# A change to a kernel

A Trainium2 kernel in raw Bass. Each change is traced through the code before it is run; then its result is given, and at the end why.

## The inputs

From the reference program:

~~~python
kernel_name = 'mk_dlrm_tower_d1_rec_r8_937e51'
~~~

The reference program's inputs, by name, type and shape:

~~~text
r_dense_features: float32 [512, 128]
ids: int32 [512, 26]
tbl_0: float32 [1250, 128]
tbl_1: float32 [1000, 128]
tbl_2: float32 [1250, 128]
tbl_3: float32 [125000, 128]
tbl_4: float32 [12500, 128]
tbl_5: float32 [1250, 128]
tbl_6: float32 [1000, 128]
tbl_7: float32 [1000, 128]
tbl_8: float32 [12500, 128]
tbl_9: float32 [12500, 128]
tbl_10: float32 [1000, 128]
tbl_11: float32 [1250, 128]
tbl_12: float32 [12500, 128]
tbl_13: float32 [1000, 128]
tbl_14: float32 [12500, 128]
tbl_15: float32 [1000, 128]
tbl_16: float32 [1000, 128]
tbl_17: float32 [1250, 128]
tbl_18: float32 [12500, 128]
tbl_19: float32 [12500, 128]
tbl_20: float32 [1250, 128]
tbl_21: float32 [1000, 128]
tbl_22: float32 [1000, 128]
tbl_23: float32 [12500, 128]
tbl_24: float32 [1000, 128]
tbl_25: float32 [1000, 128]
W_top1: float32 [607, 512]
b_top1: float32 [512]
W_top2: float32 [512, 256]
b_top2: float32 [256]
W_top3: float32 [256, 1]
~~~

## The kernel

This version passes the check below.

~~~python
from contextlib import ExitStack
import numpy as np
import concourse.bass as bass
from concourse import mybir
ALU = mybir.AluOpType
ACT = mybir.ActivationFunctionType
F32 = mybir.dt.float32
F32R = mybir.dt.float32r
I32 = mybir.dt.int32
U32 = mybir.dt.uint32
P = 128
BATCH, DIM, TABLES = 512, 128, 26
TILES = BATCH // P
FEATURES = TABLES + 1
H1, H2 = 512, 256
ROWS = [1250, 1000, 1250, 125000, 12500, 1250, 1000, 1000, 12500, 12500, 1000, 1250, 12500,
        1000, 12500, 1000, 1000, 1250, 12500, 12500, 1250, 1000, 1000, 12500, 1000, 1000]
ONEHOT = [1, 6, 7, 10, 13, 15, 16, 21]
GATHERED = [t for t in range(TABLES) if t not in ONEHOT]
NOH, NG = len(ONEHOT), len(GATHERED)
CHUNKS = 8
OH_P = ROWS[ONEHOT[0]] // CHUNKS
PARTS = 2
SLOT_FEATURE = [0] + [1 + t for t in ONEHOT] + [1 + t for t in GATHERED]
SLOTS = 32
REACH = FEATURES // 2
VECTORS = REACH + 1
QUADS = P // 4
UNITS = [(0, 12, 0), (12, 8, 1), (20, 12, 0)]
REGION_BANKS = [3, 2]
BLOCKS = 4
CLASSES = -(-VECTORS // BLOCKS)
SCALAR_MOVES = (2, 3)
GROUP = 4
GROUPS = [list(range(g, min(g + GROUP, NG))) for g in range(0, NG, GROUP)]
LANDED_BEFORE_NEXT = (1, 3)
RING = 3
WARM_UP = 24
HALVES = 2
def class_vectors(k):
    return min(BLOCKS, VECTORS - BLOCKS * k)
def block_partitions(r):
    return 32 * sum(class_vectors(k) > r for k in range(CLASSES))
def plan_steps():
    groups = [("group", t, g) for t in range(TILES) for g in range(len(GROUPS))]
    steps = [("offset", 0), ("prep", 0, 0), ("prep", 0, 1), ("offset", 1), ("prep", 1, 0), ("prep", 1, 1)]
    for i in range(NOH):
        ahead = [("offset", i + 2), ("prep", i + 2, 0), ("prep", i + 2, 1)] if i + 2 < NOH else []
        steps += ahead[0:2] + [("onehot", i)] + ahead[2:3]
        if i == 0:
            steps.append(("dense",))
        elif i <= 6:
            steps.append(groups.pop(0))
    def take(t, n):
        out = [x for x in groups[:n] if x[1] <= t]
        del groups[:len(out)]
        return out
    def layers(t):
        return [("layer1", t, 0), ("layer1", t, 1), ("layer2", t)]
    for t in range(TILES):
        mine = take(t, len(GROUPS))
        before = layers(t - 1) if t else []
        steps += mine + before[0:1] + [("gram", t, 0), ("gram", t, 1)] + (before[1:2] or take(t + 1, 1))
        steps += [("gram", t, 2)] + take(t + 1, 1) + (before[2:3] or take(t + 1, 2)) + take(t + 1, 1)
    return steps + layers(TILES - 1)
STEPS = plan_steps()
def plan_ring():
    number, emptied_by = {}, {}
    for s in STEPS:
        if s[0] not in ("offset", "prep", "gram"):
            number[s] = len(number)
            emptied_by[s] = "scalar"
            if s[0] == "layer2" or (s[0] == "layer1" and s[2] == 1) or (s[0] == "group" and s[1] and s[2] % 2):
                emptied_by[s] = "vector"
    return number, emptied_by
USE, EMPTIED_BY = plan_ring()
USES = sorted(USE, key=USE.get)
def emptied(engine, last_use):
    return sum(EMPTIED_BY[s] == engine for s in USES[:last_use + 1])
def build(nc, dense, ids_cols, ids_rows, tables, w_pairs, w_dense_a, w_dense_b, b1, w2, b2, w3, out):
    ctx = ExitStack()
    with ctx:
        def sb(name, shape, dt=F32):
            return ctx.enter_context(nc.sbuf_tensor(name, shape, dt))
        def sem(name):
            return ctx.enter_context(nc.semaphore(name))
        idx = sb("idx", [P, TILES * TABLES], I32)
        ids_bc = sb("ids_bc", [P, 4, BATCH], I32)
        row = sb("row", [P, 1])
        minus_row = sb("minus_row", [P, 1])
        ident = sb("ident", [P, P])
        dense_sb = sb("dense_sb", [P, TILES, DIM])
        gath = sb("gath", [P, 2, NG, DIM])
        xT = sb("xT", [P, TILES, QUADS, 4, SLOTS])
        table = sb("table", [P, 3, CHUNKS * DIM])
        parts = sb("parts", [P, 2, PARTS, CHUNKS * DIM], F32R)
        offset = sb("offset", [P, 3, BATCH])
        onehot = sb("onehot", [P, 2, CHUNKS, BATCH], F32R)
        overlaid = sb("overlaid", [P, REACH], I32)
        stage = sb("stage", [P, 2, 4, VECTORS, QUADS])
        pairs = sb("pairs", [P, 2, BLOCKS, P])
        wp = sb("wp", [P, BLOCKS, H1])
        wd = sb("wd", [P, 3, H1])
        denseT = sb("denseT", [P, BATCH])
        b1_sb = sb("b1_sb", [P, H1 // P])
        w2_sb = sb("w2_sb", [P, H1 // P, H2])
        b2_bc = sb("b2_bc", [P, H2])
        w3_bc = sb("w3_bc", [P, H2])
        h1T = sb("h1T", [P, 2, H1 // P, P])
        h2 = sb("h2", [P, H2])
        h2w = sb("h2w", [P, H2])
        y = sb("y", [P, TILES])
        bank = [ctx.enter_context(nc.psum_tensor(f"bank{i}", [P, 512], F32)) for i in range(RING)]
        gram = [ctx.enter_context(nc.psum_tensor(f"gram{i}", [P, 4 * banks, P], F32))
                for i, banks in enumerate(REGION_BANKS)]
        idx_loaded = sem("idx_loaded")
        ids_loaded = [sem(f"ids_loaded{i}") for i in range(NOH)]
        table_loaded = [sem(f"table_loaded{i}") for i in range(NOH)]
        dense_loaded = sem("dense_loaded")
        wd_loaded = sem("wd_loaded")
        wp_loaded = sem("wp_loaded")
        b1_loaded = sem("b1_loaded")
        w2_loaded = sem("w2_loaded")
        b2_loaded = sem("b2_loaded")
        w3_loaded = sem("w3_loaded")
        rows_in = [[sem(f"rows_in{p}_{g}") for g in range(len(GROUPS))] for p in range(2)]
        ident_zeroed = sem("ident_zeroed")
        ident_ready = sem("ident_ready")
        row_ready = sem("row_ready")
        minus_row_ready = sem("minus_row_ready")
        pads_zeroed = sem("pads_zeroed")
        wd_summed = sem("wd_summed")
        offset_ready = sem("offset_ready")
        onehots_ready = sem("onehots_ready")
        high_ready = sem("high_ready")
        parts_ready = sem("parts_ready")
        half_used = sem("half_used")
        bank_full = sem("bank_full")
        freed = {"scalar": sem("freed_by_scalar"), "vector": sem("freed_by_vector")}
        gram_full = sem("gram_full")
        base_copied = sem("base_copied")
        mask_filled = sem("mask_filled")
        mask_ready = sem("mask_ready")
        staged = sem("staged")
        moved = {"scalar": sem("moved_by_scalar"), "vector": sem("moved_by_vector")}
        denseT_copied = sem("denseT_copied")
        h2_biased = sem("h2_biased")
        y_ready = sem("y_ready")
        y_stored = sem("y_stored")
        block = ctx.enter_context(nc.Block())
        @block.sync
        def _(sp):
            sp.dma_start(idx[:], ids_cols).then_inc(idx_loaded, 16)
            def load_ids(i):
                if i >= 4:
                    sp.wait_ge(offset_ready, i - 3)
                sp.dma_start(ids_bc[0:OH_P, i % 4, :], ids_rows[i:i + 1, :].broadcast_to([OH_P, BATCH])
                             ).then_inc(ids_loaded[i], 16)
            def load_table(i):
                if i >= 3:
                    sp.wait_ge(parts_ready, HALVES * (i - 2))
                sp.dma_start(table[0:OH_P, i % 3, :],
                             tables[ONEHOT[i]].rearrange("(p c) d -> p (c d)", c=CHUNKS)
                             ).then_inc(table_loaded[i], 16)
            load_table(0)
            load_table(1)
            load_ids(1)
            load_table(2)
            load_ids(2)
            sp.dma_start(dense_sb[:], dense).then_inc(dense_loaded, 16)
            sp.dma_start(wd[:, 0, :], w_dense_a).then_inc(wd_loaded, 16)
            sp.dma_start(wd[:, 1, :], w_dense_b).then_inc(wd_loaded, 16)
            full = sum(block_partitions(r) == P for r in range(BLOCKS))
            last = block_partitions(BLOCKS - 1)
            sp.dma_start(wp[:, 0:full, :], w_pairs[:, 0:full, :]).then_inc(wp_loaded, 16)
            sp.dma_start(wp[0:last, full:BLOCKS, :], w_pairs[0:last, full:BLOCKS, :]).then_inc(wp_loaded, 16)
            for i in range(3, NOH):
                load_ids(i)
                load_table(i)
            sp.dma_start(b1_sb[:], b1).then_inc(b1_loaded, 16)
            sp.dma_start(w2_sb[:], w2).then_inc(w2_loaded, 16)
            sp.dma_start(b2_bc[:], b2.broadcast_to([P, H2])).then_inc(b2_loaded, 16)
            sp.dma_start(w3_bc[:], w3.broadcast_to([P, H2])).then_inc(w3_loaded, 16)
            for t in range(TILES):
                sp.wait_ge(y_ready, t + 1)
                sp.dma_start(out[t * P:(t + 1) * P, :], y[:, t:t + 1]).then_inc(y_stored, 16)
            sp.wait_ge(y_stored, 16 * TILES)
        @block.gpsimd
        def _(pool):
            nc.gpsimd.iota(row[:], [[0, 1]], base=0, channel_multiplier=CHUNKS,
                           allow_small_or_imprecise_dtypes=True).then_inc(row_ready, 1)
            nc.gpsimd.memset(ident[:], 0.0).then_inc(ident_zeroed, 1)
            pool.wait_ge(ident_zeroed, 1)
            nc.gpsimd.affine_select(out=ident[:], in_=ident[:], compare_op=ALU.not_equal, fill=1.0, base=0,
                                    pattern=[[-1, P]], channel_multiplier=1).then_inc(ident_ready, 1)
            for j in range(4):
                mask = overlaid[32 * j:32 * j + 32, :]
                nc.gpsimd.memset(mask, 1).then_inc(mask_filled, 1)
                pool.wait_ge(mask_filled, 3 * j + 1)
                nc.gpsimd.affine_select(out=mask, in_=mask, compare_op=ALU.is_gt, fill=0.0, base=0,
                                        pattern=[[-1, REACH]], channel_multiplier=1).then_inc(mask_filled, 1)
                pool.wait_ge(mask_filled, 3 * j + 2)
                nc.gpsimd.affine_select(out=mask, in_=mask, compare_op=ALU.is_ge, fill=0.0, base=REACH,
                                        pattern=[[1, REACH]], channel_multiplier=-1).then_inc(mask_filled, 1)
                pool.wait_ge(mask_filled, 3 * j + 3)
                pool.sem_inc(mask_ready, 1)
            pool.wait_ge(idx_loaded, 16)
            for t in range(TILES):
                for g, group in enumerate(GROUPS):
                    if t >= 2:
                        pool.wait_ge(bank_full, USE[("group", t - 2, g)] + 1)
                    for s in group:
                        nc.gpsimd.indirect_dma_start(
                            gath[:, t % 2, s, :], None, tables[GATHERED[s]],
                            bass.IndirectOffsetOnAxis(
                                idx[:, t * TABLES + GATHERED[s]:t * TABLES + GATHERED[s] + 1].bitcast(U32), 0),
                        ).then_inc(rows_in[t % 2][g], 16)
                    if g in LANDED_BEFORE_NEXT:
                        pool.wait_ge(rows_in[t % 2][g], 16 * len(group) * (t // 2 + 1))
        def unit_columns(s, first, n):
            _, t, u = s
            first_quad, quads, region = UNITS[u]
            return (stage[:, t % 2, :, 0:n, first_quad:first_quad + quads],
                    gram[region][:, 0:quads, 0:4 * FEATURES].rearrange("p q (j c) -> p j c q", j=4)[:, :, first:first + n, :])
        def moves(t, classes):
            for k in classes:
                for j in range(4):
                    n = class_vectors(k)
                    yield (pairs[32 * k:32 * k + 32, t % 2, 0:n, QUADS * j:QUADS * j + QUADS],
                           stage[32 * j:32 * j + 32, t % 2, j, BLOCKS * k:BLOCKS * k + n, :])
        def feature_bank(s):
            src = bank[USE[s] % RING]
            if s[0] == "dense":
                return (xT[:, :, :, :, 0].rearrange("p t q j -> p t j q"),
                        src[:].rearrange("p (t j q) -> p t j q", t=TILES, j=4))
            if s[0] == "onehot":
                return (xT[:, :, :, :, 1 + s[1]].rearrange("p t q j -> p t j q"),
                        src[:].rearrange("p (t j q) -> p t j q", t=TILES, j=4))
            _, t, g = s
            s0, n = 1 + NOH + GROUPS[g][0], len(GROUPS[g])
            return (xT[:, t, :, :, s0:s0 + n].rearrange("p q j s -> p s j q"),
                    src[:, 0:n * P].rearrange("p (s j q) -> p s j q", s=n, j=4))
        def hidden(s):
            _, t, half = s
            for n in range(H1 // P // HALVES):
                c = half * (H1 // P // HALVES) + n
                yield h1T[:, t % 2, c, :], bank[USE[s] % RING][:, n * P:(n + 1) * P], b1_sb[:, c:c + 1]
        @block.scalar
        def _(act):
            act.dma_start(ids_bc[0:OH_P, 0, :], ids_rows[0:1, :].broadcast_to([OH_P, BATCH])
                          ).then_inc(ids_loaded[0], 16)
            act.wait_ge(row_ready, 1)
            nc.scalar.activation(minus_row[:], row[:], ACT.Identity, scale=-1.0).then_inc(minus_row_ready, 1)
            act.wait_ge(minus_row_ready, 1)
            for s in STEPS:
                if s in USE and EMPTIED_BY[s] == "scalar":
                    act.wait_ge(bank_full, USE[s] + 1)
                if s[0] == "offset":
                    i = s[1]
                    act.wait_ge(ids_loaded[i], 16)
                    if i >= 3:
                        act.wait_ge(onehots_ready, HALVES * (i - 2))
                    nc.scalar.activation(offset[0:OH_P, i % 3, :], ids_bc[0:OH_P, i % 4, :], ACT.Identity,
                                         bias=minus_row[0:OH_P, :]).then_inc(offset_ready, 1)
                elif s[0] == "prep":
                    _, i, half = s
                    act.wait_ge(table_loaded[i], 16)
                    if i >= 2:
                        if half == 0:
                            act.wait_ge(half_used, i - 1)
                        else:
                            act.wait_ge(bank_full, USE[("onehot", i - 2)] + 1)
                    c = slice(half * CHUNKS * DIM // HALVES, (half + 1) * CHUNKS * DIM // HALVES)
                    nc.scalar.copy(parts[0:OH_P, i % 2, 0, c], table[0:OH_P, i % 3, c]).then_inc(high_ready, 1)
                elif s[0] == "gram":
                    n = len(UNITS) * s[1] + s[2]
                    act.wait_ge(gram_full, n + 1)
                    t, u = s[1:]
                    if t >= 2 and u == 0:
                        act.wait_ge(moved["vector"], t - 1)
                    dst, src = unit_columns(s, REACH, VECTORS)
                    nc.scalar.copy(dst, src).then_inc(base_copied, 1)
                    if u == len(UNITS) - 1:
                        if t >= 2:
                            act.wait_ge(bank_full, USE[("layer1", t - 2, 1)] + 1)
                        act.wait_ge(staged, n + 1)
                        for dst, src in moves(t, SCALAR_MOVES):
                            last = nc.scalar.copy(dst, src)
                        last.then_inc(moved["scalar"], 1)
                elif s[0] == "layer1" and EMPTIED_BY[s] == "scalar":
                    if s == ("layer1", 0, 0):
                        act.wait_ge(b1_loaded, 16)
                    if s[1] >= 2:
                        act.wait_ge(bank_full, USE[("layer2", s[1] - 2)] + 1)
                    for dst, src, bias in hidden(s):
                        last = nc.scalar.activation(dst, src, ACT.Relu, bias=bias)
                    last.then_inc(freed["scalar"], 1)
                elif s in USE and EMPTIED_BY[s] == "scalar":
                    if s[0] == "dense":
                        nc.scalar.copy(denseT[:], bank[USE[s] % RING][:]).then_inc(denseT_copied, 1)
                    dst, src = feature_bank(s)
                    nc.scalar.copy(dst, src).then_inc(freed["scalar"], 1)
        @block.vector
        def _(dve):
            nc.vector.memset(xT[:, :, :, :, FEATURES:SLOTS], 0.0).then_inc(pads_zeroed, 1)
            for s in STEPS:
                if s in USE and EMPTIED_BY[s] == "vector":
                    dve.wait_ge(bank_full, USE[s] + 1)
                if s[0] == "prep":
                    _, i, half = s
                    b = i % 2
                    if half == 0:
                        dve.wait_ge(offset_ready, i + 1)
                    if i >= 2:
                        if half == 0:
                            dve.wait_ge(half_used, i - 1)
                        else:
                            dve.wait_ge(bank_full, USE[("onehot", i - 2)] + 1)
                    for c in range(half * CHUNKS // HALVES, (half + 1) * CHUNKS // HALVES):
                        last = nc.vector.tensor_scalar(onehot[0:OH_P, b, c, :], offset[0:OH_P, i % 3, :], float(c),
                                                       None, ALU.is_equal)
                    last.then_inc(onehots_ready, 1)
                    dve.wait_ge(high_ready, HALVES * i + half + 1)
                    c = slice(half * CHUNKS * DIM // HALVES, (half + 1) * CHUNKS * DIM // HALVES)
                    nc.vector.tensor_tensor(parts[0:OH_P, b, 1, c], table[0:OH_P, i % 3, c],
                                            parts[0:OH_P, b, 0, c].bitcast(F32), ALU.subtract
                                            ).then_inc(parts_ready, 1)
                elif s[0] == "gram":
                    n = len(UNITS) * s[1] + s[2]
                    if n == 0:
                        dve.wait_ge(mask_ready, 4)
                    t, u = s[1:]
                    dve.wait_ge(base_copied, n + 1)
                    dst, src = unit_columns(s, 0, REACH)
                    mask = overlaid[:].unsqueeze(1).unsqueeze(3).broadcast_to([P, 4, REACH, UNITS[u][1]])
                    nc.vector.copy_predicated(dst, mask, src).then_inc(staged, 1)
                    if u == len(UNITS) - 1:
                        if t >= 2:
                            dve.wait_ge(bank_full, USE[("layer1", t - 2, 1)] + 1)
                        dve.wait_ge(staged, n + 1)
                        for dst, src in moves(t, [k for k in range(CLASSES) if k not in SCALAR_MOVES]):
                            last = nc.vector.tensor_copy(dst, src)
                        last.then_inc(moved["vector"], 1)
                elif s[0] == "layer1" and EMPTIED_BY[s] == "vector":
                    if s == ("layer1", 0, 1):
                        dve.wait_ge(b1_loaded, 16)
                    if s[1] >= 2:
                        dve.wait_ge(bank_full, USE[("layer2", s[1] - 2)] + 1)
                    for dst, src, bias in hidden(s):
                        last = nc.vector.tensor_scalar(dst, src, bias, 0.0, ALU.add, ALU.max)
                    last.then_inc(freed["vector"], 1)
                elif s[0] == "layer2":
                    t = s[1]
                    if t == 0:
                        dve.wait_ge(b2_loaded, 16)
                        dve.wait_ge(w3_loaded, 16)
                    else:
                        dve.wait_ge(y_ready, t)
                    nc.vector.tensor_tensor(h2[:], bank[USE[s] % RING][:, 0:H2], b2_bc[:], ALU.add
                                            ).then_inc(freed["vector"], 1)
                    dve.wait_ge(freed["vector"], emptied("vector", USE[s]))
                    nc.vector.scalar_tensor_tensor(out=h2w[:], in0=h2[:], scalar=0.0, in1=w3_bc[:], op0=ALU.max,
                                                   op1=ALU.mult, accum_out=y[:, t:t + 1]).then_inc(y_ready, 1)
                elif s in USE and EMPTIED_BY[s] == "vector":
                    dst, src = feature_bank(s)
                    nc.vector.tensor_copy(dst, src).then_inc(freed["vector"], 1)
                if s == ("dense",):
                    dve.wait_ge(wd_loaded, 32)
                    nc.vector.tensor_tensor(wd[:, 2, :], wd[:, 0, :], wd[:, 1, :], ALU.add).then_inc(wd_summed, 1)
        @block.tensor
        def _(pe):
            def wait_emptied(last_use):
                for engine in freed:
                    if emptied(engine, last_use):
                        pe.wait_ge(freed[engine], emptied(engine, last_use))
            pe.wait_ge(ident_ready, 1)
            for _ in range(WARM_UP):
                nc.tensor.transpose(bank[0][:, 0:P], ident[:], ident[:])
            for s in STEPS:
                if s in USE:
                    dst = bank[USE[s] % RING]
                    if USE[s] >= RING:
                        wait_emptied(USE[s] - RING)
                if s[0] == "dense":
                    pe.wait_ge(dense_loaded, 16)
                    for t in range(TILES):
                        last = nc.tensor.transpose(dst[:, t * P:(t + 1) * P], dense_sb[:, t, :], ident[:])
                    last.then_inc(bank_full, 1)
                elif s[0] == "onehot":
                    i = s[1]
                    for c in range(CHUNKS):
                        if c % (CHUNKS // HALVES) == 0:
                            half = HALVES * i + c // (CHUNKS // HALVES)
                            pe.wait_ge(onehots_ready, half + 1)
                            pe.wait_ge(parts_ready, half + 1)
                        for part in range(PARTS):
                            last = nc.tensor.matmul(dst[:], parts[0:OH_P, i % 2, part, c * DIM:(c + 1) * DIM],
                                                    onehot[0:OH_P, i % 2, c, :],
                                                    start=(c == 0 and part == 0),
                                                    stop=(c == CHUNKS - 1 and part == PARTS - 1))
                        if c == CHUNKS // HALVES - 1:
                            last.then_inc(half_used, 1)
                    last.then_inc(bank_full, 1)
                elif s[0] == "group":
                    _, t, g = s
                    pe.wait_ge(rows_in[t % 2][g], 16 * len(GROUPS[g]) * (t // 2 + 1))
                    for n, slot in enumerate(GROUPS[g]):
                        last = nc.tensor.transpose(dst[:, n * P:(n + 1) * P], gath[:, t % 2, slot, :], ident[:])
                    last.then_inc(bank_full, 1)
                elif s[0] == "gram":
                    _, t, u = s
                    n = len(UNITS) * t + u
                    if n == 0:
                        pe.wait_ge(pads_zeroed, 1)
                    if u == 0:
                        wait_emptied(max(USE[x] for x in USE if x[0] in ("dense", "onehot") or
                                         (x[0] == "group" and x[1] == t)))
                    first_quad, quads, region = UNITS[u]
                    earlier = [m for m in range(n) if UNITS[m % len(UNITS)][2] == region]
                    if earlier:
                        pe.wait_ge(staged, earlier[-1] + 1)
                    for q in range(quads):
                        quad = xT[:, t, first_quad + q, :, :]
                        last = nc.tensor.matmul(gram[region][:, q, 0:4 * FEATURES], quad, quad[:, :, 0:FEATURES],
                                                start=True, stop=True)
                    last.then_inc(gram_full, 1)
                elif s[0] == "layer1":
                    _, t, half = s
                    if t == 0:
                        pe.wait_ge(wd_summed, 1)
                        pe.wait_ge(denseT_copied, 1)
                        pe.wait_ge(wp_loaded, 32)
                    for engine in moved:
                        pe.wait_ge(moved[engine], t + 1)
                    for n in range(H1 // P // HALVES):
                        h = slice((half * (H1 // P // HALVES) + n) * P, (half * (H1 // P // HALVES) + n + 1) * P)
                        to = dst[:, n * P:(n + 1) * P]
                        nc.tensor.matmul(to, wd[:, 2, h], denseT[:, t * P:(t + 1) * P], start=True, stop=False)
                        for r in range(BLOCKS):
                            k = block_partitions(r)
                            last = nc.tensor.matmul(to, wp[0:k, r, h], pairs[0:k, t % 2, r, :],
                                                    start=False, stop=(r == BLOCKS - 1))
                    last.then_inc(bank_full, 1)
                elif s[0] == "layer2":
                    t = s[1]
                    if t == 0:
                        pe.wait_ge(w2_loaded, 16)
                    for c in range(H1 // P):
                        if c % (H1 // P // HALVES) == 0:
                            half = ("layer1", t, c // (H1 // P // HALVES))
                            pe.wait_ge(freed[EMPTIED_BY[half]], emptied(EMPTIED_BY[half], USE[half]))
                        last = nc.tensor.matmul(dst[:, 0:H2], h1T[:, t % 2, c, :], w2_sb[:, c, :],
                                                start=(c == 0), stop=(c == H1 // P - 1))
                    last.then_inc(bank_full, 1)
def pair_rows():
    first = np.cumsum([0] + [FEATURES - 1 - f for f in range(FEATURES - 1)])
    rows = np.full((P, BLOCKS), -1)
    for m in range(VECTORS):
        for slot in range(FEATURES):
            column = m if m < slot <= m + REACH and m < REACH else m + REACH
            if (slot - column) % FEATURES in range(1, REACH + 1):
                lo, hi = sorted((SLOT_FEATURE[slot], SLOT_FEATURE[column]))
                rows[32 * (m // BLOCKS) + slot, m % BLOCKS] = DIM + first[lo] + hi - lo - 1
    assert sorted(rows[rows >= 0]) == list(range(DIM, DIM + FEATURES * REACH))
    return rows
def kernel(**inputs):
    import concourse.bacc as bacc
    from concourse.bass_utils import run_bass_kernel_spmd
    w1 = np.asarray(inputs["W_top1"])
    ids = np.asarray(inputs["ids"])
    rows = pair_rows()
    w_pairs = np.zeros((P, BLOCKS, H1), w1.dtype)
    w_pairs[rows >= 0] = w1[rows[rows >= 0]]
    arrays = {
        "dense": np.asarray(inputs["r_dense_features"]).reshape(TILES, P, DIM).transpose(1, 0, 2),
        "ids_cols": ids.reshape(TILES, P, TABLES).transpose(1, 0, 2).reshape(P, TILES * TABLES),
        "ids_rows": ids.T[ONEHOT],
        **{f"tbl_{t}": np.asarray(inputs[f"tbl_{t}"]) for t in range(TABLES)},
        "w_pairs": w_pairs,
        "w_dense_a": w1[:DIM],
        "w_dense_b": w1[-DIM:],
        "b1": np.asarray(inputs["b_top1"]).reshape(H1 // P, P).T,
        "w2": np.asarray(inputs["W_top2"]).reshape(H1 // P, P, H2).transpose(1, 0, 2),
        "b2": np.asarray(inputs["b_top2"]).reshape(1, H2),
        "w3": np.asarray(inputs["W_top3"]).reshape(1, H2),
    }
    arrays = {f"in_{k}": np.ascontiguousarray(v) for k, v in arrays.items()}
    nc = bacc.Bacc("TRN2", target_bir_lowering=False, num_devices=1)
    aps = {k[3:]: nc.dram_tensor(k, v.shape, mybir.dt.from_np(v.dtype), kind="ExternalInput").ap()
           for k, v in arrays.items()}
    out = nc.dram_tensor("out", (BATCH, 1), F32, kind="ExternalOutput").ap()
    build(nc, aps["dense"], aps["ids_cols"], aps["ids_rows"], [aps[f"tbl_{t}"] for t in range(TABLES)],
          aps["w_pairs"], aps["w_dense_a"], aps["w_dense_b"], aps["b1"], aps["w2"], aps["b2"], aps["w3"], out)
    return run_bass_kernel_spmd(nc, [arrays], core_ids=[0]).results[0]["out"]
~~~

## The check

Each version is built for the chip and then run in the instruction-level simulator with its race detector on. The run must end, and the outputs must be finite and agree with the reference within bounds. A version can fail by a data race, a semaphore race, a deadlock, NaN or inf, wrong values, a read of memory that it has not written, or a refusal by the build. The simulator fills memory that was never written with NaN and refuses most reads of bytes that still belong to an earlier tile.

## Change 1, to the kernel above

~~~diff
--- before.py
+++ after.py
@@ -15,26 +15,27 @@
 H1, H2 = 512, 256
 ROWS = [1250, 1000, 1250, 125000, 12500, 1250, 1000, 1000, 12500, 12500, 1000, 1250, 12500,
         1000, 12500, 1000, 1000, 1250, 12500, 12500, 1250, 1000, 1000, 12500, 1000, 1000]
-ONEHOT = [1, 6, 7, 10, 13, 15, 16, 21]
+ONEHOT = [1, 6, 7, 10, 13, 15, 16, 21, 22, 24, 25]
 GATHERED = [t for t in range(TABLES) if t not in ONEHOT]
 NOH, NG = len(ONEHOT), len(GATHERED)
 CHUNKS = 8
-OH_P = ROWS[ONEHOT[0]] // CHUNKS
+PADDED_ROWS = P * CHUNKS
 PARTS = 2
 SLOT_FEATURE = [0] + [1 + t for t in ONEHOT] + [1 + t for t in GATHERED]
 SLOTS = 32
 REACH = FEATURES // 2
 VECTORS = REACH + 1
 QUADS = P // 4
-UNITS = [(0, 12, 0), (12, 8, 1), (20, 12, 0)]
-REGION_BANKS = [3, 2]
+UNITS = [(0, 8, 0), (8, 8, 1), (16, 8, 0), (24, 8, 1)]
+REGION_BANKS = [2, 2]
 BLOCKS = 4
 CLASSES = -(-VECTORS // BLOCKS)
 SCALAR_MOVES = (2, 3)
 GROUP = 4
 GROUPS = [list(range(g, min(g + GROUP, NG))) for g in range(0, NG, GROUP)]
-LANDED_BEFORE_NEXT = (1, 3)
-RING = 3
+RING = 4
+GROUP_BEHIND = {1: 1, 3: 1, 4: 1, 6: 1, 7: 1, 9: 1, 10: 1}
+LANDED_BEFORE_NEXT = (0, 1, 2, 3)
 WARM_UP = 24
 HALVES = 2
 def class_vectors(k):
@@ -43,34 +44,39 @@
     return 32 * sum(class_vectors(k) > r for k in range(CLASSES))
 def plan_steps():
     groups = [("group", t, g) for t in range(TILES) for g in range(len(GROUPS))]
-    steps = [("offset", 0), ("prep", 0, 0), ("prep", 0, 1), ("offset", 1), ("prep", 1, 0), ("prep", 1, 1)]
-    for i in range(NOH):
-        ahead = [("offset", i + 2), ("prep", i + 2, 0), ("prep", i + 2, 1)] if i + 2 < NOH else []
-        steps += ahead[0:2] + [("onehot", i)] + ahead[2:3]
-        if i == 0:
-            steps.append(("dense",))
-        elif i <= 6:
-            steps.append(groups.pop(0))
     def take(t, n):
         out = [x for x in groups[:n] if x[1] <= t]
         del groups[:len(out)]
         return out
+    def ahead(i):
+        if i >= NOH:
+            return [], []
+        return [("bcast", i), ("offset", i), ("prep", i, 0)], [("prep", i, 1)]
+    steps = []
+    for i in range(2):
+        steps += ahead(i)[0] + ahead(i)[1]
+    for i in range(NOH):
+        first, second = ahead(i + 2)
+        steps += first + [("onehot", i)] + second
+        if i == 0:
+            steps.append(("dense",))
+        steps += take(TILES, GROUP_BEHIND.get(i, 0))
     def layers(t):
         return [("layer1", t, 0), ("layer1", t, 1), ("layer2", t)]
     for t in range(TILES):
-        mine = take(t, len(GROUPS))
+        steps += take(t, len(GROUPS))
         before = layers(t - 1) if t else []
-        steps += mine + before[0:1] + [("gram", t, 0), ("gram", t, 1)] + (before[1:2] or take(t + 1, 1))
-        steps += [("gram", t, 2)] + take(t + 1, 1) + (before[2:3] or take(t + 1, 2)) + take(t + 1, 1)
+        steps += [("gram", t, 0), ("gram", t, 1)] + take(t + 1, 1 if t == 0 else 0) + before[0:2]
+        steps += [("gram", t, 2), ("gram", t, 3)] + before[2:3]
     return steps + layers(TILES - 1)
 STEPS = plan_steps()
 def plan_ring():
     number, emptied_by = {}, {}
     for s in STEPS:
-        if s[0] not in ("offset", "prep", "gram"):
+        if s[0] not in ("bcast", "offset", "prep", "gram"):
             number[s] = len(number)
             emptied_by[s] = "scalar"
-            if s[0] == "layer2" or (s[0] == "layer1" and s[2] == 1) or (s[0] == "group" and s[1] and s[2] % 2):
+            if s[0] == "layer2" or (s[0] == "layer1" and s[2] == 1) or (s[0] == "group" and s[1] > 1 and s[2] % 2):
                 emptied_by[s] = "vector"
     return number, emptied_by
 USE, EMPTIED_BY = plan_ring()
@@ -85,8 +91,9 @@
         def sem(name):
             return ctx.enter_context(nc.semaphore(name))
         idx = sb("idx", [P, TILES * TABLES], I32)
-        ids_bc = sb("ids_bc", [P, 4, BATCH], I32)
-        row = sb("row", [P, 1])
+        ids_in = sb("ids_in", [NOH, BATCH], I32)
+        ids_r = sb("ids_r", [NOH, BATCH], F32R)
+        pick = sb("pick", [NOH, NOH], F32R)
         minus_row = sb("minus_row", [P, 1])
         ident = sb("ident", [P, P])
         dense_sb = sb("dense_sb", [P, TILES, DIM])
@@ -114,7 +121,10 @@
         gram = [ctx.enter_context(nc.psum_tensor(f"gram{i}", [P, 4 * banks, P], F32))
                 for i, banks in enumerate(REGION_BANKS)]
         idx_loaded = sem("idx_loaded")
-        ids_loaded = [sem(f"ids_loaded{i}") for i in range(NOH)]
+        ids_loaded = sem("ids_loaded")
+        ids_rounded = sem("ids_rounded")
+        pick_ready = sem("pick_ready")
+        bcast_full = sem("bcast_full")
         table_loaded = [sem(f"table_loaded{i}") for i in range(NOH)]
         dense_loaded = sem("dense_loaded")
         wd_loaded = sem("wd_loaded")
@@ -126,7 +136,6 @@
         rows_in = [[sem(f"rows_in{p}_{g}") for g in range(len(GROUPS))] for p in range(2)]
         ident_zeroed = sem("ident_zeroed")
         ident_ready = sem("ident_ready")
-        row_ready = sem("row_ready")
         minus_row_ready = sem("minus_row_ready")
         pads_zeroed = sem("pads_zeroed")
         wd_summed = sem("wd_summed")
@@ -151,32 +160,23 @@
         @block.sync
         def _(sp):
             sp.dma_start(idx[:], ids_cols).then_inc(idx_loaded, 16)
-            def load_ids(i):
-                if i >= 4:
-                    sp.wait_ge(offset_ready, i - 3)
-                sp.dma_start(ids_bc[0:OH_P, i % 4, :], ids_rows[i:i + 1, :].broadcast_to([OH_P, BATCH])
-                             ).then_inc(ids_loaded[i], 16)
             def load_table(i):
                 if i >= 3:
                     sp.wait_ge(parts_ready, HALVES * (i - 2))
-                sp.dma_start(table[0:OH_P, i % 3, :],
-                             tables[ONEHOT[i]].rearrange("(p c) d -> p (c d)", c=CHUNKS)
+                sp.dma_start(table[:, i % 3, :], tables[ONEHOT[i]].rearrange("(p c) d -> p (c d)", c=CHUNKS)
                              ).then_inc(table_loaded[i], 16)
             load_table(0)
             load_table(1)
-            load_ids(1)
+            sp.dma_start(dense_sb[:], dense).then_inc(dense_loaded, 16)
             load_table(2)
-            load_ids(2)
-            sp.dma_start(dense_sb[:], dense).then_inc(dense_loaded, 16)
             sp.dma_start(wd[:, 0, :], w_dense_a).then_inc(wd_loaded, 16)
             sp.dma_start(wd[:, 1, :], w_dense_b).then_inc(wd_loaded, 16)
+            for i in range(3, NOH):
+                load_table(i)
             full = sum(block_partitions(r) == P for r in range(BLOCKS))
             last = block_partitions(BLOCKS - 1)
             sp.dma_start(wp[:, 0:full, :], w_pairs[:, 0:full, :]).then_inc(wp_loaded, 16)
             sp.dma_start(wp[0:last, full:BLOCKS, :], w_pairs[0:last, full:BLOCKS, :]).then_inc(wp_loaded, 16)
-            for i in range(3, NOH):
-                load_ids(i)
-                load_table(i)
             sp.dma_start(b1_sb[:], b1).then_inc(b1_loaded, 16)
             sp.dma_start(w2_sb[:], w2).then_inc(w2_loaded, 16)
             sp.dma_start(b2_bc[:], b2.broadcast_to([P, H2])).then_inc(b2_loaded, 16)
@@ -187,13 +187,13 @@
             sp.wait_ge(y_stored, 16 * TILES)
         @block.gpsimd
         def _(pool):
-            nc.gpsimd.iota(row[:], [[0, 1]], base=0, channel_multiplier=CHUNKS,
-                           allow_small_or_imprecise_dtypes=True).then_inc(row_ready, 1)
             nc.gpsimd.memset(ident[:], 0.0).then_inc(ident_zeroed, 1)
             pool.wait_ge(ident_zeroed, 1)
             nc.gpsimd.affine_select(out=ident[:], in_=ident[:], compare_op=ALU.not_equal, fill=1.0, base=0,
                                     pattern=[[-1, P]], channel_multiplier=1).then_inc(ident_ready, 1)
-            for j in range(4):
+            nc.gpsimd.iota(minus_row[:], [[0, 1]], base=0, channel_multiplier=-CHUNKS,
+                           allow_small_or_imprecise_dtypes=True).then_inc(minus_row_ready, 1)
+            def build_mask(j):
                 mask = overlaid[32 * j:32 * j + 32, :]
                 nc.gpsimd.memset(mask, 1).then_inc(mask_filled, 1)
                 pool.wait_ge(mask_filled, 3 * j + 1)
@@ -215,6 +215,8 @@
                             bass.IndirectOffsetOnAxis(
                                 idx[:, t * TABLES + GATHERED[s]:t * TABLES + GATHERED[s] + 1].bitcast(U32), 0),
                         ).then_inc(rows_in[t % 2][g], 16)
+                    if t == 0:
+                        build_mask(g)
                     if g in LANDED_BEFORE_NEXT:
                         pool.wait_ge(rows_in[t % 2][g], 16 * len(group) * (t // 2 + 1))
         def unit_columns(s, first, n):
@@ -222,6 +224,8 @@
             first_quad, quads, region = UNITS[u]
             return (stage[:, t % 2, :, 0:n, first_quad:first_quad + quads],
                     gram[region][:, 0:quads, 0:4 * FEATURES].rearrange("p q (j c) -> p j c q", j=4)[:, :, first:first + n, :])
+        def bcast_bank(i):
+            return gram[i % 2][:, 0:BATCH // P, :].rearrange("p a b -> p (a b)")
         def moves(t, classes):
             for k in classes:
                 for j in range(4):
@@ -247,21 +251,22 @@
                 yield h1T[:, t % 2, c, :], bank[USE[s] % RING][:, n * P:(n + 1) * P], b1_sb[:, c:c + 1]
         @block.scalar
         def _(act):
-            act.dma_start(ids_bc[0:OH_P, 0, :], ids_rows[0:1, :].broadcast_to([OH_P, BATCH])
-                          ).then_inc(ids_loaded[0], 16)
-            act.wait_ge(row_ready, 1)
-            nc.scalar.activation(minus_row[:], row[:], ACT.Identity, scale=-1.0).then_inc(minus_row_ready, 1)
+            act.dma_start(ids_in[:], ids_rows).then_inc(ids_loaded, 16)
+            act.wait_ge(ident_ready, 1)
+            nc.scalar.copy(pick[:], ident[0:NOH, 0:NOH]).then_inc(pick_ready, 1)
+            act.wait_ge(ids_loaded, 16)
+            nc.scalar.copy(ids_r[:], ids_in[:]).then_inc(ids_rounded, 1)
             act.wait_ge(minus_row_ready, 1)
             for s in STEPS:
                 if s in USE and EMPTIED_BY[s] == "scalar":
                     act.wait_ge(bank_full, USE[s] + 1)
                 if s[0] == "offset":
                     i = s[1]
-                    act.wait_ge(ids_loaded[i], 16)
+                    act.wait_ge(bcast_full, i + 1)
                     if i >= 3:
                         act.wait_ge(onehots_ready, HALVES * (i - 2))
-                    nc.scalar.activation(offset[0:OH_P, i % 3, :], ids_bc[0:OH_P, i % 4, :], ACT.Identity,
-                                         bias=minus_row[0:OH_P, :]).then_inc(offset_ready, 1)
+                    nc.scalar.activation(offset[:, i % 3, :], bcast_bank(i), ACT.Identity,
+                                         bias=minus_row[:]).then_inc(offset_ready, 1)
                 elif s[0] == "prep":
                     _, i, half = s
                     act.wait_ge(table_loaded[i], 16)
@@ -271,7 +276,7 @@
                         else:
                             act.wait_ge(bank_full, USE[("onehot", i - 2)] + 1)
                     c = slice(half * CHUNKS * DIM // HALVES, (half + 1) * CHUNKS * DIM // HALVES)
-                    nc.scalar.copy(parts[0:OH_P, i % 2, 0, c], table[0:OH_P, i % 3, c]).then_inc(high_ready, 1)
+                    nc.scalar.copy(parts[:, i % 2, 0, c], table[:, i % 3, c]).then_inc(high_ready, 1)
                 elif s[0] == "gram":
                     n = len(UNITS) * s[1] + s[2]
                     act.wait_ge(gram_full, n + 1)
@@ -317,13 +322,13 @@
                         else:
                             dve.wait_ge(bank_full, USE[("onehot", i - 2)] + 1)
                     for c in range(half * CHUNKS // HALVES, (half + 1) * CHUNKS // HALVES):
-                        last = nc.vector.tensor_scalar(onehot[0:OH_P, b, c, :], offset[0:OH_P, i % 3, :], float(c),
+                        last = nc.vector.tensor_scalar(onehot[:, b, c, :], offset[:, i % 3, :], float(c),
                                                        None, ALU.is_equal)
                     last.then_inc(onehots_ready, 1)
                     dve.wait_ge(high_ready, HALVES * i + half + 1)
                     c = slice(half * CHUNKS * DIM // HALVES, (half + 1) * CHUNKS * DIM // HALVES)
-                    nc.vector.tensor_tensor(parts[0:OH_P, b, 1, c], table[0:OH_P, i % 3, c],
-                                            parts[0:OH_P, b, 0, c].bitcast(F32), ALU.subtract
+                    nc.vector.tensor_tensor(parts[:, b, 1, c], table[:, i % 3, c],
+                                            parts[:, b, 0, c].bitcast(F32), ALU.subtract
                                             ).then_inc(parts_ready, 1)
                 elif s[0] == "gram":
                     n = len(UNITS) * s[1] + s[2]
@@ -381,6 +386,15 @@
                     dst = bank[USE[s] % RING]
                     if USE[s] >= RING:
                         wait_emptied(USE[s] - RING)
+                if s[0] == "bcast":
+                    i = s[1]
+                    if i == 0:
+                        pe.wait_ge(pick_ready, 1)
+                        pe.wait_ge(ids_rounded, 1)
+                    if i >= 2:
+                        pe.wait_ge(offset_ready, i - 1)
+                    nc.tensor.matmul(bcast_bank(i), pick[:, i:i + 1].broadcast_to([NOH, P]), ids_r[:],
+                                     start=True, stop=True).then_inc(bcast_full, 1)
                 if s[0] == "dense":
                     pe.wait_ge(dense_loaded, 16)
                     for t in range(TILES):
@@ -394,8 +408,8 @@
                             pe.wait_ge(onehots_ready, half + 1)
                             pe.wait_ge(parts_ready, half + 1)
                         for part in range(PARTS):
-                            last = nc.tensor.matmul(dst[:], parts[0:OH_P, i % 2, part, c * DIM:(c + 1) * DIM],
-                                                    onehot[0:OH_P, i % 2, c, :],
+                            last = nc.tensor.matmul(dst[:], parts[:, i % 2, part, c * DIM:(c + 1) * DIM],
+                                                    onehot[:, i % 2, c, :],
                                                     start=(c == 0 and part == 0),
                                                     stop=(c == CHUNKS - 1 and part == PARTS - 1))
                         if c == CHUNKS // HALVES - 1:
@@ -412,6 +426,7 @@
                     n = len(UNITS) * t + u
                     if n == 0:
                         pe.wait_ge(pads_zeroed, 1)
+                        pe.wait_ge(offset_ready, NOH)
                     if u == 0:
                         wait_emptied(max(USE[x] for x in USE if x[0] in ("dense", "onehot") or
                                          (x[0] == "group" and x[1] == t)))
@@ -475,7 +490,8 @@
         "dense": np.asarray(inputs["r_dense_features"]).reshape(TILES, P, DIM).transpose(1, 0, 2),
         "ids_cols": ids.reshape(TILES, P, TABLES).transpose(1, 0, 2).reshape(P, TILES * TABLES),
         "ids_rows": ids.T[ONEHOT],
-        **{f"tbl_{t}": np.asarray(inputs[f"tbl_{t}"]) for t in range(TABLES)},
+        **{f"tbl_{t}": np.asarray(inputs[f"tbl_{t}"]) for t in GATHERED},
+        **{f"tbl_{t}": np.pad(np.asarray(inputs[f"tbl_{t}"]), ((0, PADDED_ROWS - ROWS[t]), (0, 0))) for t in ONEHOT},
         "w_pairs": w_pairs,
         "w_dense_a": w1[:DIM],
         "w_dense_b": w1[-DIM:],
~~~

### Trace

1. Diff in order.
   - Constants: `ONEHOT` grows to 11, so NOH=11 and NG=15. `PADDED_ROWS`=1024, four `UNITS` of 8 quads, `REGION_BANKS` [2, 2], `RING` 4, `GROUP_BEHIND`, `LANDED_BEFORE_NEXT` all four groups.
   - `plan_steps`: new "bcast" steps and a new order. `plan_ring` excludes bcast and moves tile 1 groups to scalar.
   - Buffers: `ids_bc` and `row` go; `ids_in`, `ids_r` and `pick` come. Semaphores: `ids_loaded` (single), `ids_rounded`, `pick_ready`, `bcast_full`; `row_ready` goes.
   - Sync: no `load_ids`; full 128-partition table loads, now before `wp`.
   - Gpsimd: iota writes `minus_row` directly; masks are built between gathers.
   - `bcast_bank(i)` lies in `gram[i % 2]`. Scalar: loads ids, rounds, reads the offset from PSUM.
   - Vector and tensor: 128 partitions; bcast matmul; first gram waits `offset_ready` NOH. Host: pads one-hot tables.

2. Shapes. `ROWS` at 1, 6, 7, 10, 13, 15, 16, 21, 22, 24, 25 is 1000 each. `np.pad` adds 24 rows, giving 1024 = 128*8, which fits `"(p c) d -> p (c d)"`. GROUPS has sizes 4, 4, 4, 3. Feature slots are 0, 1..11 and 12..26, so the last group fills 24..26 and the pads at 27:32 meet them. Every xT slot has a writer.

3. Space. SBUF loses 8192 bytes of `ids_bc` and 3*2*128*4=3072 of `gath`, and gains 2048+2048+44, so it shrinks. PSUM: 4 ring banks plus 2+2 is 8, exactly the Trainium skill's PSUM page figure. A unit has 8 quads of 512 bytes, 4096 bytes, two banks; each 108-column output stays inside one bank.

4. Do the plan and its groups cover everything? `GROUP_BEHIND` takes seven: (0,0..3), (1,0..2). At t=0, `take(0, 4)` sees (1,3) first and takes none; after gram(0,1), `take(1, 1)` takes (1,3). At t=1 `take(1, 4)` sees (2,0), none. At t=2 and t=3 it takes four each. That is 16, and gram(1,0) follows (1,3). Units cover quads 0..31.

5. Is the new id path written before it is read? Scalar waits `ident_ready` and writes `pick`, then waits `ids_loaded` 16 and writes `ids_r`. PE at bcast 0 waits `pick_ready` and `ids_rounded`. `minus_row` comes from iota with -8 per partition, and scalar waits `minus_row_ready` before STEPS. All three have waits on completion increments.

6. Is the bcast value right? Stationary `pick[:, i:i+1].broadcast_to([NOH, P])` is 11x128 with row i ones; moving is 11x512; each of the 128 output partitions gets ids row i. Output is 512 fp32 columns, one bank. Ids are below 1000 (10 significant bits), while the passing `parts` scheme relies on F32R keeping a high part; rounding of such small integers should be exact, though the Trainium skill does not state F32R's width. Offset is id-8p, and equality with c in 0..7 picks row 8p+c. Partitions 125..127 never match, and their table is zero. The zero-step stationary is the one unusual operand; both operands are F32R written by an engine copy, and K is 11 partitions from 0. No printed rule forbids it.

7. Is a gram bank overwritten or hit by two engines during bcast? bcast 0 goes to gram[0], bcast 1 to gram[1]. bcast 2 waits `offset_ready` 1, so offset 0 has left gram[0]. A middle trip, bcast 6, waits 5, so offset 4 is done. The last, bcast 10 in gram[0], waits 9, so offset 8 is done. While scalar reads one region, PE writes the other. gram(0,0) waits `offset_ready` 11, clearing both regions before real grams.

8. Are offset, parts, onehot and table slots safe? Offset 3 waits `onehots_ready` 2, both halves of prep 0; offset 10 waits 16, preps 0..7, and slot 10%3=1 was last used by 7. Prep i half 0 waits `half_used` i-1, so onehot i-2's first half is consumed, and half 1 waits its `bank_full`. Table 10 waits `parts_ready` 16, the last readers of table 7; the scalar copy precedes through `high_ready`. No slot is reused early.

9. Does the loop deadlock? Around i=3: PE does bcast 5 (needs offset_ready 4, offset 3 earlier), onehot 3 (needs prep 3 halves, earlier). Scalar offset 5 needs bcast 5, then prep(5,0) needs half_used 4 from onehot 3, which needs only use-4 drains, all earlier in scalar's order. prep(5,1) stands after onehot 3 and its bank_full exists. For the last trips `ahead` returns empty lists. The dense step's `wd_loaded` wait is fed by DMAs issued before `load_table(3)`. `wp`, now later than all table loads, is first needed at layer1(0,0), after the one-hot phase. No cycle.

10. Pool. `build_mask(g)` runs for g=0..3 at t=0, so `mask_filled` reaches 12 in sequence with 3j+1..3j+3, and `mask_ready` reaches 4. The gathers need only `idx_loaded` for t=0 and 1; at t=2 pool waits `bank_full` of group(0,g). Landed waits are 16*4 (48 for group 3) per pass, and t=2's increments on the same semaphore come only after PE passed its t=0 wait. The thresholds cannot be met by a later pass.

11. Gram regions. n=2 finds earlier 0 and waits `staged` 1; n=3 finds 1 and waits 2; n=4 finds 2 and waits 3; n=15 finds 13 and waits 14. Vector reads a unit only after `base_copied`, so scalar and vector do not share a bank. Banks respect the skill's warning that any two engines in one bank and quadrant collide.

12. Layers and ring. layer1(t-1) sits between gram(t,1) and gram(t,2) and needs `moved` t, incremented at gram(t-1,3), earlier. gram(2,3) moves overwrite pairs[0] and wait layer1(0,1), which is in t=1. layer1(2) writes h1T[0] after layer2(0), also earlier. The ring distance `USE[s] - RING` and modulo both use 4, and `emptied` recounts by engine, so moving tile 1's groups to scalar stays consistent. Warm-up writes bank[0] on the same PE, whose matmuls complete in order by the Trainium skill's TensorE page.

13. Weighing. No race, cycle or unwritten read was found. The riskiest new access is the bcast matmul into `gram[i % 2]`, closed by `pe.wait_ge(offset_ready, i - 1)` and, towards the grams, by `pe.wait_ge(offset_ready, NOH)`. Remaining doubt is the builder's view of a zero-step F32R stationary and F32R width. The forecast is a pass.

Verdict before the run: it passes the check (chance of passing: 88 in 100).

### Result

The version failed with a data race.

~~~text
RaceCondition: Serialization hazard (Pool instruction with Q7 core 2 reading SBUF partitions 32-47 then Pool instruction with Q7 core 0 reading SBUF partitions 32-47): the earlier instruction completes at semaphore $124 >= 64 and engine Pool has only waited for $124 >= 0 when the current instruction issues; two Q7 cores both reading, or both writing, the same 16 SBUF partitions at the same time can corrupt data and hang the Pool engine (seen on trn2 hardware). Make the Pool engine wait for the earlier instruction's completion before it issues the current one.
Earlier instruction:
I-130 :  PL DMACopy out=[dt.float32@gath_set+896:[[3840, 128], [1, 128]]] in=[dt.float32@in_tbl_11_set:[[128, 1250], [1, 128]], dt.uint32@idx_set+11:[[104, 128], [1, 1]], R[Pool_last_index_128]] queue=qPoolDynamic mode=Copy oob_is_err=True cce_op=AluOpType.bypass single_packet=False ant_dge_precooked=False  update:S[rows_in0_1]+=16
Current instruction:
I-133 :  PL TensorScalarAffineSelect wait:S[mask_filled]>=4 out=[dt.int32@overlaid_set+416:[[13, 32], [1, 13]]] in=[R[Pool_zero], dt.int32@overlaid_set+416:[[13, 32], [1, 13]]] base=0 pattern=[[-1, 13]] channel_multiplier=1 compare_op=AluOpType.is_gt fill_value=nan  update:S[mask_filled]++1
~~~

## Trying a fix

The message pairs I-130 with I-133. I-130 writes `gath` at offset 896 = 7*128: slot 7, table 11, the last gather of group 1. Its `idx` read spans 128 partitions, so core 2 takes 32-47. I-133 is the first `affine_select` of `build_mask(1)`; its operand starts at partition 32, so core 0 takes 32-47. I-130 completes at `rows_in0_1` 64 = 4*16, while Pool has waited for 0. The added `build_mask(g)` stands before `pool.wait_ge(rows_in[t % 2][g], ...)`; its `mask_filled` waits cover no gather. Masks 2 and 3, starting at 64 and 96, have the same slip; mask 0 keeps native cores. A repair must wait for the group's gathers before its mask. The landed wait already exists for all four groups, so moving the mask behind it suffices and keeps the interleaving.

~~~diff
--- before.py
+++ after.py
@@ -216,8 +216,8 @@
                                 idx[:, t * TABLES + GATHERED[s]:t * TABLES + GATHERED[s] + 1].bitcast(U32), 0),
                         ).then_inc(rows_in[t % 2][g], 16)
+                    if g in LANDED_BEFORE_NEXT:
+                        pool.wait_ge(rows_in[t % 2][g], 16 * len(group) * (t // 2 + 1))
                     if t == 0:
                         build_mask(g)
-                    if g in LANDED_BEFORE_NEXT:
-                        pool.wait_ge(rows_in[t % 2][g], 16 * len(group) * (t // 2 + 1))
         def unit_columns(s, first, n):
             _, t, u = s
~~~

At tile 0 Pool now waits for 64, 64, 64 and 48 before masks 0 to 3, so no gather is outstanding when a mask starts. Each mask ends with a wait for `mask_filled` 3j+3, which covers the next gather. Counts and space stay unchanged, and tile 0 gathers need only `idx_loaded`, so `mask_ready` still reaches 4 without a cycle. The remaining risk is a second fault, hidden by the first, in the id broadcast or the new step order. Chance of passing: 88 in 100.

The patched version passed the check.

The run bears out that the missing landed wait was the fault; the patched version was not run on a chip. It cures the fault at masks 1 to 3; no run tested one alone. It gives up the overlap of a mask with its own group's gathers. "A repair must wait for the group's gathers before its mask" is too strong: calling `build_mask` for all four blocks before the gather loop, as the first kernel orders them, would also do.

## Why change 1 failed

The rule comes from the message: when different Q7 cores both read, or both write, the same 16 partitions in two Pool instructions, Pool must wait for the earlier instruction's completion before it issues the later one. Before the change every mask was built ahead of the first gather, and each mask ended with a wait on its last `mask_filled` increment.

The hazard is real on trn2, so corrupt data or a hung Pool engine is possible. The memset wait between the pair might in practice hold core 0 back, since the Trainium skill's GPSIMD page makes completion need all eight cores; whether it covers the gather's reads was not run.

The trace in hindsight. Step 10 went wrong. It followed "`mask_filled` reaches 12 in sequence" and the landed thresholds, and judged only the counts. It never asked which Q7 core serves which partitions when a Pool instruction on a 32-partition block follows one on all 128. The printed lines give the block's start partition and the place of the call: `mask = overlaid[32 * j:32 * j + 32, :]`, and the call placed before the `rows_in` wait. Step 13's "No race" rested on that.

The same mask lines stand in the first passing kernel. Moving them behind the gathers kept their own waits, but lost the order that kept them clear of the gathers.

The recounted numbers of steps 2 to 4 hold: all one-hot tables have 1000 rows, 7+1+4+4=16 groups, 8192+3072 bytes freed. The patched version keeps the bcast path, which step 13 called riskiest, without a failure in the simulator.

To carry over. When a change moves Pool compute on a block starting off partition 0 next to gathers or other Pool work that touches the same partitions, count the Q7 cores from each operand's start and look for a wait that covers the earlier instruction's completion. Correct counts on another semaphore do not by themselves supply it for a gather.
